# Pacing helper `hold` in the feed-forward and retention loops rewritten from a semaphore wait to a small engine instruction, with its call sites reordered

A Trainium2 kernel in raw Bass, reviewed for correctness before it was run.

## The reference

~~~python
import numpy as np
import jax
import jax.numpy as jnp
def _softmax(x, axis=-1):
    return jax.nn.softmax(x, axis=axis)
def _gelu(x):
    return jax.nn.gelu(x, approximate=True)
def _silu(x):
    return jax.nn.silu(x)
def _sigmoid(x):
    return jax.nn.sigmoid(x)
def _layernorm(x, axis=-1, eps=1e-05):
    m = jnp.mean(x, axis=axis, keepdims=True)
    v = jnp.var(x, axis=axis, keepdims=True)
    return (x - m) / jnp.sqrt(v + eps)
def _scatter_add(tgt, idx, src, axis=0):
    return tgt.at[idx].add(src)
def _segment_sum(src, seg, n):
    return jax.ops.segment_sum(src, seg, n)
kernel_name = 'mk_macaron_d1_jaxref_r8_806b67'
def setup_inputs(seed: int=0):
    np.random.seed(seed)
    _w = jnp.asarray
    def _L0_attn_setup():
        import jax, jax.numpy as jnp
        import numpy as np
        L, H, D_MODEL, FFN = (2, 8, 128, 512)
        HD = D_MODEL // H
        SCALE_BASE = 64
        EPS = 1e-05
        def _layernorm(x, w, b):
            mu = x.mean(-1, keepdims=True)
            var = ((x - mu) ** 2).mean(-1, keepdims=True)
            return (x - mu) * jax.lax.rsqrt(var + EPS) * w + b
        def _groupnorm(y, w, b):
            B, S, _ = y.shape
            yg = y.reshape(B, S, H, HD)
            mu = yg.mean(-1, keepdims=True)
            var = ((yg - mu) ** 2).mean(-1, keepdims=True)
            yn = ((yg - mu) * jax.lax.rsqrt(var + EPS)).reshape(B, S, H * HD)
            return yn * w + b
        def _xpos_tables(S):
            scale_vec = (np.arange(0, HD, 2) + 0.4 * HD) / (1.4 * HD)
            power = (np.arange(S, dtype=np.float64) / SCALE_BASE)[:, None]
            scale = scale_vec[None, :] ** power
            half = HD // 2
            inv_freq = 1.0 / 10000.0 ** (np.arange(half, dtype=np.float64) / half)
            ang = np.arange(S, dtype=np.float64)[:, None] * inv_freq[None, :]
            sin, cos = (np.sin(ang), np.cos(ang))
            dup = lambda m: jnp.asarray(np.repeat(m, 2, axis=-1).astype(np.float32))
            return (dup(sin * scale), dup(cos * scale), dup(sin / scale), dup(cos / scale))
        def _rotate_every_two(x):
            x1, x2 = (x[..., ::2], x[..., 1::2])
            return jnp.stack((-x2, x1), axis=-1).reshape(x.shape)
        def _decay_mask(S):
            gammas = 1.0 - np.exp(np.linspace(np.log(1.0 / 32), np.log(1.0 / 64), H))
            n = np.arange(S)[:, None]
            m = np.arange(S)[None, :]
            diff = (n - m).astype(np.float64)
            D = np.where(n >= m, gammas[:, None, None] ** diff[None], 0.0)
            return jnp.asarray(D.astype(np.float32))
        key = jax.random.key(seed)
        ks = jax.random.split(key, 8)
        B, S = (2, 256)
        rn = lambda k, shape, s: jax.random.normal(k, shape, dtype=jnp.float32) * s
        return {'X': rn(ks[0], (B, S, D_MODEL), 1.0), 'ln1_w': jnp.ones((L, D_MODEL), jnp.float32), 'ln1_b': jnp.zeros((L, D_MODEL), jnp.float32), 'ln2_w': jnp.ones((L, D_MODEL), jnp.float32), 'ln2_b': jnp.zeros((L, D_MODEL), jnp.float32), 'WQ': rn(ks[1], (L, H, D_MODEL, HD), 1.0 / D_MODEL), 'WK': rn(ks[2], (L, H, D_MODEL, HD), 1.0 / D_MODEL), 'WV': rn(ks[3], (L, H, D_MODEL, HD), 1.0 / D_MODEL), 'gn_w': jnp.ones((L, D_MODEL), jnp.float32), 'gn_b': jnp.zeros((L, D_MODEL), jnp.float32), 'WG': rn(ks[4], (L, D_MODEL, D_MODEL), 1.0 / D_MODEL), 'WO': rn(ks[5], (L, D_MODEL, D_MODEL), 1.0 / D_MODEL), 'ffn_w1': rn(ks[6], (L, D_MODEL, FFN), 1.0 / np.sqrt(D_MODEL)), 'ffn_b1': jnp.zeros((L, FFN), jnp.float32), 'ffn_w2': rn(ks[7], (L, FFN, D_MODEL), 1.0 / np.sqrt(FFN)), 'ffn_b2': jnp.zeros((L, D_MODEL), jnp.float32)}
    _L0_attn_in = _L0_attn_setup()
    def _L0_ffn_setup():
        import jax, jax.numpy as jnp
        import numpy as np
        NUM_EXPERTS = 8
        TOP_K = 2
        NUM_GRIDS = 8
        INV_DENOM = 0.5
        GRID = np.linspace(-1.2, 0.2, NUM_GRIDS).astype(np.float32)
        LN_EPS = 1e-05
        def _layernorm(x, g, b):
            mu = x.mean(-1, keepdims=True)
            var = x.var(-1, keepdims=True)
            return (x - mu) * jax.lax.rsqrt(var + LN_EPS) * g + b
        def _rswaf(x, grid):
            t = jnp.tanh((x[..., None] - grid) * INV_DENOM)
            return 1.0 - t * t
        key = jax.random.key(seed)
        ks = jax.random.split(key, 8)
        B, S, H, F = (1, 256, 128, 512)
        F2 = F // 2
        E2 = NUM_EXPERTS // 2
        G = NUM_GRIDS
        s = 0.02
        return {'hidden_states': jax.random.normal(ks[0], (B, S, H), jnp.float32), 'gate_W': jax.random.normal(ks[1], (H, NUM_EXPERTS), jnp.float32) * s, 'mlp_W1': jax.random.normal(ks[2], (E2, H, F), jnp.float32) * s, 'mlp_b1': jnp.zeros((E2, F), jnp.float32), 'mlp_W2': jax.random.normal(ks[3], (E2, F, H), jnp.float32) * s, 'mlp_b2': jnp.zeros((E2, H), jnp.float32), 'kan_ln_g0': jnp.ones((E2, H), jnp.float32), 'kan_ln_b0': jnp.zeros((E2, H), jnp.float32), 'kan_sl_W0': jax.random.normal(ks[4], (E2, H * G, F2), jnp.float32) * s, 'kan_sl_b0': jnp.zeros((E2, F2), jnp.float32), 'kan_ln_g1': jnp.ones((E2, F2), jnp.float32), 'kan_ln_b1': jnp.zeros((E2, F2), jnp.float32), 'kan_sl_W1': jax.random.normal(ks[5], (E2, F2 * G, H), jnp.float32) * s, 'kan_sl_b1': jnp.zeros((E2, H), jnp.float32)}
    _L0_ffn_in = _L0_ffn_setup()
    _d = {'L0_attn_X': _L0_attn_in['X'], 'L0_attn_ln1_w': _L0_attn_in['ln1_w'], 'L0_attn_ln1_b': _L0_attn_in['ln1_b'], 'L0_attn_ln2_w': _L0_attn_in['ln2_w'], 'L0_attn_ln2_b': _L0_attn_in['ln2_b'], 'L0_attn_WQ': _L0_attn_in['WQ'], 'L0_attn_WK': _L0_attn_in['WK'], 'L0_attn_WV': _L0_attn_in['WV'], 'L0_attn_gn_w': _L0_attn_in['gn_w'], 'L0_attn_gn_b': _L0_attn_in['gn_b'], 'L0_attn_WG': _L0_attn_in['WG'], 'L0_attn_WO': _L0_attn_in['WO'], 'L0_attn_ffn_w1': _L0_attn_in['ffn_w1'], 'L0_attn_ffn_b1': _L0_attn_in['ffn_b1'], 'L0_attn_ffn_w2': _L0_attn_in['ffn_w2'], 'L0_attn_ffn_b2': _L0_attn_in['ffn_b2'], 'L0_ffn_gate_W': _L0_ffn_in['gate_W'], 'L0_ffn_mlp_W1': _L0_ffn_in['mlp_W1'], 'L0_ffn_mlp_b1': _L0_ffn_in['mlp_b1'], 'L0_ffn_mlp_W2': _L0_ffn_in['mlp_W2'], 'L0_ffn_mlp_b2': _L0_ffn_in['mlp_b2'], 'L0_ffn_kan_ln_g0': _L0_ffn_in['kan_ln_g0'], 'L0_ffn_kan_ln_b0': _L0_ffn_in['kan_ln_b0'], 'L0_ffn_kan_sl_W0': _L0_ffn_in['kan_sl_W0'], 'L0_ffn_kan_sl_b0': _L0_ffn_in['kan_sl_b0'], 'L0_ffn_kan_ln_g1': _L0_ffn_in['kan_ln_g1'], 'L0_ffn_kan_ln_b1': _L0_ffn_in['kan_ln_b1'], 'L0_ffn_kan_sl_W1': _L0_ffn_in['kan_sl_W1'], 'L0_ffn_kan_sl_b1': _L0_ffn_in['kan_sl_b1']}
    _x0 = _d['L0_attn_X']
    _d['L0_attn_X'] = jax.random.normal(jax.random.fold_in(jax.random.key(seed), 1), (8, 512, 128), dtype=_x0.dtype)
    del _x0
    return _d
def reference(L0_attn_X, L0_attn_ln1_w, L0_attn_ln1_b, L0_attn_ln2_w, L0_attn_ln2_b, L0_attn_WQ, L0_attn_WK, L0_attn_WV, L0_attn_gn_w, L0_attn_gn_b, L0_attn_WG, L0_attn_WO, L0_attn_ffn_w1, L0_attn_ffn_b1, L0_attn_ffn_w2, L0_attn_ffn_b2, L0_ffn_gate_W, L0_ffn_mlp_W1, L0_ffn_mlp_b1, L0_ffn_mlp_W2, L0_ffn_mlp_b2, L0_ffn_kan_ln_g0, L0_ffn_kan_ln_b0, L0_ffn_kan_sl_W0, L0_ffn_kan_sl_b0, L0_ffn_kan_ln_g1, L0_ffn_kan_ln_b1, L0_ffn_kan_sl_W1, L0_ffn_kan_sl_b1):
    def _L0_attn_ref(X, ln1_w, ln1_b, ln2_w, ln2_b, WQ, WK, WV, gn_w, gn_b, WG, WO, ffn_w1, ffn_b1, ffn_w2, ffn_b2):
        import jax, jax.numpy as jnp
        import numpy as np
        L, H, D_MODEL, FFN = (2, 8, 128, 512)
        HD = D_MODEL // H
        SCALE_BASE = 64
        EPS = 1e-05
        def _layernorm(x, w, b):
            mu = x.mean(-1, keepdims=True)
            var = ((x - mu) ** 2).mean(-1, keepdims=True)
            return (x - mu) * jax.lax.rsqrt(var + EPS) * w + b
        def _groupnorm(y, w, b):
            B, S, _ = y.shape
            yg = y.reshape(B, S, H, HD)
            mu = yg.mean(-1, keepdims=True)
            var = ((yg - mu) ** 2).mean(-1, keepdims=True)
            yn = ((yg - mu) * jax.lax.rsqrt(var + EPS)).reshape(B, S, H * HD)
            return yn * w + b
        def _xpos_tables(S):
            scale_vec = (np.arange(0, HD, 2) + 0.4 * HD) / (1.4 * HD)
            power = (np.arange(S, dtype=np.float64) / SCALE_BASE)[:, None]
            scale = scale_vec[None, :] ** power
            half = HD // 2
            inv_freq = 1.0 / 10000.0 ** (np.arange(half, dtype=np.float64) / half)
            ang = np.arange(S, dtype=np.float64)[:, None] * inv_freq[None, :]
            sin, cos = (np.sin(ang), np.cos(ang))
            dup = lambda m: jnp.asarray(np.repeat(m, 2, axis=-1).astype(np.float32))
            return (dup(sin * scale), dup(cos * scale), dup(sin / scale), dup(cos / scale))
        def _rotate_every_two(x):
            x1, x2 = (x[..., ::2], x[..., 1::2])
            return jnp.stack((-x2, x1), axis=-1).reshape(x.shape)
        def _decay_mask(S):
            gammas = 1.0 - np.exp(np.linspace(np.log(1.0 / 32), np.log(1.0 / 64), H))
            n = np.arange(S)[:, None]
            m = np.arange(S)[None, :]
            diff = (n - m).astype(np.float64)
            D = np.where(n >= m, gammas[:, None, None] ** diff[None], 0.0)
            return jnp.asarray(D.astype(np.float32))
        B, S, _ = X.shape
        sinq, cosq, sink, cosk = _xpos_tables(S)
        Dm = _decay_mask(S)
        for i in range(L):
            Xn = _layernorm(X, ln1_w[i], ln1_b[i])
            Q = jnp.einsum('bsd,hdk->bhsk', Xn, WQ[i])
            K = jnp.einsum('bsd,hdk->bhsk', Xn, WK[i])
            V = jnp.einsum('bsd,hdk->bhsk', Xn, WV[i])
            Q = Q * cosq + _rotate_every_two(Q) * sinq
            K = K * cosk + _rotate_every_two(K) * sink
            scores = jnp.einsum('bhsk,bhtk->bhst', Q, K) * Dm[None]
            Yh = jnp.einsum('bhst,bhtk->bhsk', scores, V)
            Y = Yh.transpose(0, 2, 1, 3).reshape(B, S, H * HD)
            Y = _groupnorm(Y, gn_w[i], gn_b[i])
            G = jax.nn.silu(Xn @ WG[i])
            Y = G * Y @ WO[i] + X
            Yn = _layernorm(Y, ln2_w[i], ln2_b[i])
            X = jax.nn.silu(Yn @ ffn_w1[i] + ffn_b1[i]) @ ffn_w2[i] + ffn_b2[i] + Y
        return X
    def _L0_ffn_ref(hidden_states, gate_W, mlp_W1, mlp_b1, mlp_W2, mlp_b2, kan_ln_g0, kan_ln_b0, kan_sl_W0, kan_sl_b0, kan_ln_g1, kan_ln_b1, kan_sl_W1, kan_sl_b1):
        import jax, jax.numpy as jnp
        import numpy as np
        NUM_EXPERTS = 8
        TOP_K = 2
        NUM_GRIDS = 8
        INV_DENOM = 0.5
        GRID = np.linspace(-1.2, 0.2, NUM_GRIDS).astype(np.float32)
        LN_EPS = 1e-05
        def _layernorm(x, g, b):
            mu = x.mean(-1, keepdims=True)
            var = x.var(-1, keepdims=True)
            return (x - mu) * jax.lax.rsqrt(var + LN_EPS) * g + b
        def _rswaf(x, grid):
            t = jnp.tanh((x[..., None] - grid) * INV_DENOM)
            return 1.0 - t * t
        B, S, H = hidden_states.shape
        E2, _, F2 = (kan_sl_W0.shape[0], kan_sl_W0.shape[1], kan_sl_W0.shape[2])
        G = NUM_GRIDS
        x = hidden_states.reshape(-1, H)
        T = x.shape[0]
        logits = x @ gate_W
        probs = jax.nn.softmax(logits.astype(jnp.float32), axis=-1)
        rw, sel = jax.lax.top_k(probs, TOP_K)
        rw = rw / rw.sum(axis=-1, keepdims=True)
        w_full = jnp.sum(jax.nn.one_hot(sel, NUM_EXPERTS, dtype=rw.dtype) * rw[..., None], axis=1)
        w_full = w_full.astype(x.dtype)
        h = jnp.einsum('th,ehf->etf', x, mlp_W1) + mlp_b1[:, None, :]
        h = jax.nn.gelu(h, approximate=False)
        mlp_out = jnp.einsum('etf,efh->eth', h, mlp_W2) + mlp_b2[:, None, :]
        grid = jnp.asarray(GRID)
        h0 = _layernorm(x[None], kan_ln_g0[:, None, :], kan_ln_b0[:, None, :])
        basis0 = _rswaf(h0, grid).reshape(E2, T, H * G)
        z = jnp.einsum('eti,eio->eto', basis0, kan_sl_W0) + kan_sl_b0[:, None, :]
        h1 = _layernorm(z, kan_ln_g1[:, None, :], kan_ln_b1[:, None, :])
        basis1 = _rswaf(h1, grid).reshape(E2, T, F2 * G)
        kan_out = jnp.einsum('eti,eio->eto', basis1, kan_sl_W1) + kan_sl_b1[:, None, :]
        expert_out = jnp.concatenate([mlp_out, kan_out], axis=0)
        out = jnp.einsum('eth,te->th', expert_out, w_full)
        return out.reshape(B, S, H)
    x = L0_attn_X
    x = x + 0.5 * _L0_ffn_ref(_layernorm(x, axis=-1), L0_ffn_gate_W, L0_ffn_mlp_W1, L0_ffn_mlp_b1, L0_ffn_mlp_W2, L0_ffn_mlp_b2, L0_ffn_kan_ln_g0, L0_ffn_kan_ln_b0, L0_ffn_kan_sl_W0, L0_ffn_kan_sl_b0, L0_ffn_kan_ln_g1, L0_ffn_kan_ln_b1, L0_ffn_kan_sl_W1, L0_ffn_kan_sl_b1)
    x = x + _L0_attn_ref(_layernorm(x, axis=-1), L0_attn_ln1_w, L0_attn_ln1_b, L0_attn_ln2_w, L0_attn_ln2_b, L0_attn_WQ, L0_attn_WK, L0_attn_WV, L0_attn_gn_w, L0_attn_gn_b, L0_attn_WG, L0_attn_WO, L0_attn_ffn_w1, L0_attn_ffn_b1, L0_attn_ffn_w2, L0_attn_ffn_b2)
    x = x + 0.5 * _L0_ffn_ref(_layernorm(x, axis=-1), L0_ffn_gate_W, L0_ffn_mlp_W1, L0_ffn_mlp_b1, L0_ffn_mlp_W2, L0_ffn_mlp_b2, L0_ffn_kan_ln_g0, L0_ffn_kan_ln_b0, L0_ffn_kan_sl_W0, L0_ffn_kan_sl_b0, L0_ffn_kan_ln_g1, L0_ffn_kan_ln_b1, L0_ffn_kan_sl_W1, L0_ffn_kan_sl_b1)
    return x
_drawn_inputs = setup_inputs
def setup_inputs(seed=0):
    import zlib
    import numpy as np
    out = dict(_drawn_inputs(seed))
    spreads = {'L0_attn_ln1_w': (1.0, 0.6),
     'L0_attn_ln1_b': (0.0, 0.8),
     'L0_attn_ln2_w': (1.0, 0.2),
     'L0_attn_ln2_b': (0.0, 0.1),
     'L0_attn_gn_w': (1.0, 0.6),
     'L0_attn_gn_b': (0.0, 0.8),
     'L0_attn_ffn_b1': (0.0, 0.1),
     'L0_attn_ffn_b2': (0.0, 0.1),
     'L0_ffn_mlp_b1': (0.0, 0.782),
     'L0_ffn_mlp_b2': (0.0, 0.1),
     'L0_ffn_kan_ln_g0': (1.0, 0.6),
     'L0_ffn_kan_ln_b0': (0.0, 2.0),
     'L0_ffn_kan_sl_b0': (0.0, 0.413),
     'L0_ffn_kan_ln_g1': (1.0, 0.6),
     'L0_ffn_kan_ln_b1': (0.0, 0.8),
     'L0_ffn_kan_sl_b1': (0.0, 0.1)}
    factors = {'L0_attn_WQ': 8.0,
     'L0_attn_WK': 8.0,
     'L0_attn_WV': 8.0,
     'L0_attn_WG': 8.0,
     'L0_attn_WO': 8.0,
     'L0_ffn_mlp_W1': 2.945}
    for name, (base, spread) in spreads.items():
        noise = np.random.default_rng([zlib.crc32(name.encode()), seed]).standard_normal(out[name].shape)
        drawn = base * np.exp(spread * noise) if base else spread * noise
        out[name] = jnp.asarray(drawn.astype(out[name].dtype))
    for name, factor in factors.items():
        out[name] = (out[name] * factor).astype(out[name].dtype)
    return out
~~~

## The kernel before

This version passed the check below.

Parts that the change does not touch are left out, as marked.

~~~python
from contextlib import ExitStack
import concourse.bass as bass
import numpy as np
from concourse import mybir
F32 = mybir.dt.float32
ACT = mybir.ActivationFunctionType
ALU = mybir.AluOpType
AX_X = mybir.AxisListType.X
P = 128
EPS = 1e-5
NE = 4
NG = 8
FM = 512
F2 = 256
T = 1024
TC = T // P
NT = 4
BANK = 512
RING = 6
L0 = NG
L1 = 2 * NG
SLABS = L0 + L1
LOOK = 4
NL = 2
NH = 8
HD = P // NH
S = 512
NC = S // P
NB = 8
SLOTS = 2
NEG_HALF_GRID = -0.5 * np.linspace(-1.2, 0.2, NG).astype(np.float32)
COLS = {}
_at = 0
for _name, _n in (("gate", 8), ("kan_g0", NE), ("kan_b0", NE), ("kan_g1", 2 * NE), ("kan_b1", 2 * NE),
                  ("mlp_b1", 4 * NE), ("mlp_b2", NE), ("ln1_w", NL), ("ln1_b", NL), ("ln2_w", NL), ("ln2_b", NL),
                  ("gn_w", NL), ("gn_b", NL), ("ffn_b1", 4 * NL), ("neg_half_grid", NG), ("head_mask", NH),
                  ("decay_chunk", 1)):
    COLS[_name] = (_at, _at + _n)
    _at += _n
NCOLS = _at
def build(nc, A):
    ctx = ExitStack()
    with ctx:
        def sb(name, shape, stack=ctx):
            return stack.enter_context(nc.sbuf_tensor(name, shape, F32))
        def sem(name):
            return ctx.enter_context(nc.semaphore(name))
        small_in = sem("small_in")
        x_all = sb("x_all", [P, NB * NC, P])
        cols = sb("cols", [P, NCOLS])
        ident = sb("ident", [P, P])
        ones = sb("ones", [P, P])
        neg_half = sb("neg_half", [P, 64])
        tril = sb("tril", [P, 8, 8])
        w0 = sb("w0", [P, NE, NG, F2])
        w1 = sb("w1", [P, NE, 2, NG, P])
        mw1 = sb("mw1", [P, NE, FM])
        mw2 = sb("mw2", [P, NE, 4, P])
        z_bias = sb("z_bias", [P, NE, 2])
        o_bias = sb("o_bias", [P, NE])
        scale0 = sb("scale0", [P, NE])
        bias0 = sb("bias0", [P, NE, NG])
        scale1 = sb("scale1", [P, 2 * NE])
        bias1 = sb("bias1", [P, 2 * NE, NG])
        psum = ctx.enter_context(nc.psum_tensor("psum", [P, 8, BANK], F32))
        def hold(eng):
            eng.wait_ge(small_in, 64)
        def col(name, i=0, n=1):
            a = COLS[name][0] + i
            return cols[:, a:a + n]
        with ExitStack() as tmp:
            kan_rows = sb("kan_rows", [1, NE, F2 + P], tmp)
            row_mean = sb("row_mean", [P, NE, NG], tmp)
            bias_mean = sb("bias_mean", [1, NE], tmp)
            x_in = sem("x_in")
            w0_in = [sem(f"w0_in{e}") for e in range(NE)]
            w1_in = sem("w1_in")
            mlp_in = sem("mlp_in")
            prep_step = sem("prep_step")
            w0_centred = sem("w0_centred")
            sums_done = sem("sums_done")
            prep_done = sem("prep_done")
            with nc.Block() as block:
                @block.sync
                def _(sp):
                    for dst, src in ((cols[:], A["cols"]), (ident[:], A["ident"]), (tril[:], A["tril"]),
                                     (kan_rows[:], A["kan_rows"])):
                        sp.dma_start(dst, src).then_inc(small_in, 16)
                    for e in range(NE):
                        sp.dma_start(w0[:, e], A["w0"][:, e]).then_inc(w0_in[e], 16)
                    sp.dma_start(x_all[:], A["x"]).then_inc(x_in, 16)
                    sp.dma_start(w1[:], A["w1"]).then_inc(w1_in, 16)
                    sp.dma_start(mw1[:], A["mw1"]).then_inc(mlp_in, 16)
                    sp.dma_start(mw2[:], A["mw2"]).then_inc(mlp_in, 16)
                    sp.wait_ge(x_in, 16)
                    sp.wait_ge(mlp_in, 32)
                @block.vector
                def _(dve):
                    done = [0]
                    def step(ins):
                        done[0] += 1
                        ins.then_inc(prep_step, 1)
                        dve.wait_ge(prep_step, done[0])
                    nc.vector.memset(ones[:], 1.0).then_inc(prep_done, 1)
                    nc.vector.memset(neg_half[:], -0.5).then_inc(prep_done, 1)
                    dve.wait_ge(small_in, 64)
                    nc.vector.tensor_scalar(scale0[:], col("kan_g0", 0, NE), 0.5, None, ALU.mult).then_inc(prep_done, 1)
                    nc.vector.tensor_scalar(scale1[:], col("kan_g1", 0, 2 * NE), 0.5, None,
                                            ALU.mult).then_inc(prep_done, 1)
                    nc.vector.scalar_tensor_tensor(
                        out=bias0[:], in0=col("kan_b0", 0, NE).unsqueeze(2).to_broadcast([P, NE, NG]), scalar=0.5,
                        in1=col("neg_half_grid", 0, NG).unsqueeze(1).to_broadcast([P, NE, NG]),
                        op0=ALU.mult, op1=ALU.add).then_inc(prep_done, 1)
                    nc.vector.scalar_tensor_tensor(
                        out=bias1[:], in0=col("kan_b1", 0, 2 * NE).unsqueeze(2).to_broadcast([P, 2 * NE, NG]),
                        scalar=0.5, in1=col("neg_half_grid", 0, NG).unsqueeze(1).to_broadcast([P, 2 * NE, NG]),
                        op0=ALU.mult, op1=ALU.add).then_inc(prep_done, 1)
                    rows = kan_rows[:, :, 0:F2]
                    step(nc.vector.tensor_reduce(bias_mean[:], rows, AX_X, ALU.add))
                    step(nc.vector.tensor_scalar(bias_mean[:], bias_mean[:], 1.0 / F2, None, ALU.mult))
                    nc.vector.tensor_tensor(rows, rows, bias_mean[:].unsqueeze(2).to_broadcast([1, NE, F2]),
                                            ALU.subtract).then_inc(w0_centred, 1)
                    for e in range(NE):
                        dve.wait_ge(w0_in[e], 16)
                        step(nc.vector.tensor_reduce(row_mean[:, e], w0[:, e], AX_X, ALU.add))
                        step(nc.vector.tensor_scalar(row_mean[:, e], row_mean[:, e], 1.0 / F2, None, ALU.mult))
                        nc.vector.tensor_tensor(w0[:, e], w0[:, e],
# ... lines 128 to 157 left out
        def feed_forward(tag):
            tmp = ExitStack()
            with tmp:
# ... lines 161 to 202 left out
                shifted = sem(f"shifted_{tag}")
                exp_done = sem(f"exp_done_{tag}")
                tanh_done = sem(f"tanh_done_{tag}")
                basis_ready = sem(f"basis_ready_{tag}")
                slab_used = sem(f"slab_used_{tag}")
                hid_done = sem(f"hid_done_{tag}")
                gelu_done = sem(f"gelu_done_{tag}")
                hid_used = sem(f"hid_used_{tag}")
                z_sq_ready = sem(f"z_sq_ready_{tag}")
                zc_ready = sem(f"zc_ready_{tag}")
                z_sum_ready = sem(f"z_sum_ready_{tag}")
                z_var_done = sem(f"z_var_done_{tag}")
                z_var_ready = sem(f"z_var_ready_{tag}")
                z_rstd_ready = sem(f"z_rstd_ready_{tag}")
                diag_ready = sem(f"diag_ready_{tag}")
                bc_done = sem(f"bc_done_{tag}")
                n1_ready = sem(f"n1_ready_{tag}")
                eo_ready = sem(f"eo_ready_{tag}")
                eo_turned = sem(f"eo_turned_{tag}")
                acc_done = sem(f"acc_done_{tag}")
                DVE_STEPS = 16
                with nc.Block() as block:
                    @block.gpsimd
                    def _(pool):
                        with pool.Fori(0, NT) as i:
                            nc.gpsimd.tensor_copy(acc[:], x_all[:, bass.ds(i * TC, TC), :]).then_inc(x_copied, 1)
                            for k in range(2):
                                pool.wait_ge(var_asked, i * 2 + k + 1)
                                nc.gpsimd.tensor_tensor(rstd[:], var_eps[:], neg_half[:, 0:TC],
                                                        ALU.pow).then_inc(rstd_given, 1)
                            for e in range(NE):
                                pool.wait_ge(z_sq_ready, i * 2 * NE + 2 * e + 2)
                                nc.gpsimd.tensor_tensor(z_sq[:, 0], z_sq[:, 0], z_sq[:, 1],
                                                        ALU.add).then_inc(z_sum_ready, 1)
                                pool.wait_ge(z_var_ready, i * NE + e + 1)
                                nc.gpsimd.tensor_tensor(z_rstd[:], z_var[:], neg_half[:, 0:TC],
                                                        ALU.pow).then_inc(z_rstd_ready, 1)
                            hold(pool)
                            pool.wait_ge(acc_done, (i + 1) * 2 * NE)
                            nc.gpsimd.tensor_copy(x_all[:, bass.ds(i * TC, TC), :], acc[:]).then_inc(x_stored, 1)
                            pool.wait_ge(x_stored, i + 1)
                    @block.vector
                    def _(dve):
                        with dve.Fori(0, NT) as i:
                            done = [0]
                            def step(ins):
                                done[0] += 1
                                ins.then_inc(dve_step, 1)
                                dve.wait_ge(dve_step, i * DVE_STEPS + done[0])
                            def normalise(dst, src, k):
                                for c in range(TC):
                                    last = nc.vector.bn_stats(stats[:, c], src[:, c])
                                hold(dve)
                                step(last)
                                for c in range(TC):
                                    last = nc.vector.bn_aggr(mean_var[:, c], stats[:, c])
                                step(last)
                                nc.vector.tensor_scalar(var_eps[:], mean_var[:, :, 1], EPS, None,
                                                        ALU.add).then_inc(var_asked, 1)
                                dve.wait_ge(rstd_given, i * 2 + k + 1)
                                for c in range(TC):
                                    last = nc.vector.tensor_scalar(dst[:, c], src[:, c], mean_var[:, c, 0:1],
                                                                   rstd[:, c:c + 1], ALU.subtract, ALU.mult)
                                last.then_inc(norm_ready, 1)
                                dve.wait_ge(norm_ready, i * 2 + k + 1)
                            dve.wait_ge(x_copied, i + 1)
                            normalise(a_tok, acc, 0)
                            normalise(n_tok, a_tok, 1)
                            dve.wait_ge(logits_done, i + 1)
                            step(nc.vector.tensor_reduce(top[:], ps_logit, AX_X, ALU.max))
                            nc.vector.tensor_tensor(probs[:], ps_logit, top[:].unsqueeze(2).to_broadcast([P, TC, 8]),
                                                    ALU.subtract).then_inc(shifted, 1)
                            dve.wait_ge(exp_done, i + 1)
                            step(nc.vector.tensor_reduce(e_sum[:], probs[:], AX_X, ALU.add))
                            step(nc.vector.reciprocal(e_sum[:], e_sum[:]))
                            step(nc.vector.tensor_tensor(probs[:], probs[:],
                                                         e_sum[:].unsqueeze(2).to_broadcast([P, TC, 8]), ALU.mult))
                            pj = probs[:].unsqueeze(2).to_broadcast([P, TC, 8, 8])
                            pi = probs[:].unsqueeze(3).to_broadcast([P, TC, 8, 8])
                            nc.vector.tensor_tensor(above[:], pj, pi, ALU.is_gt)
                            step(nc.vector.tensor_tensor(equal[:], pj, pi, ALU.is_equal))
                            step(nc.vector.tensor_tensor(equal[:], equal[:],
                                                         tril[:].unsqueeze(1).to_broadcast([P, TC, 8, 8]), ALU.mult))
                            step(nc.vector.tensor_tensor(above[:], above[:], equal[:], ALU.add))
                            step(nc.vector.tensor_reduce(rank[:], above[:], AX_X, ALU.add))
                            step(nc.vector.scalar_tensor_tensor(out=gates[:], in0=rank[:], scalar=1.5, in1=probs[:],
                                                                op0=ALU.is_lt, op1=ALU.mult))
                            step(nc.vector.tensor_reduce(e_sum[:], gates[:], AX_X, ALU.add))
                            step(nc.vector.reciprocal(e_sum[:], e_sum[:]))
                            step(nc.vector.scalar_tensor_tensor(
                                out=gates[:], in0=gates[:], scalar=0.5,
# ... lines 294 to 299 left out
                            def accumulate(e, kan):
                                n = 2 * e + kan
                                dve.wait_ge(eo_turned, i * 2 * NE + n + 1)
                                for c in range(TC):
                                    g = (NE if kan else 0) + e
                                    last = nc.vector.scalar_tensor_tensor(
                                        out=acc[:, c], in0=ps_ht[:, c], scalar=gates[:, c, g:g + 1],
                                        in1=acc[:, c], op0=ALU.mult, op1=ALU.add)
                                last.then_inc(acc_done, 1)
                                dve.wait_ge(acc_done, i * 2 * NE + n + 1)
                            for e in range(NE):
                                for s in range(L0):
# ... lines 312 to 315 left out
                                nc.vector.tensor_scalar(z_var[:], ps_var, 1.0 / F2, EPS, ALU.mult,
                                                        ALU.add).then_inc(z_var_ready, 1)
                                dve.wait_ge(z_rstd_ready, i * NE + e + 1)
                                nc.vector.tensor_tensor(diag[:], ident[:].unsqueeze(1).to_broadcast([P, TC, P]),
# ... lines 320 to 332 left out
                    def _(act):
                        with act.Fori(0, NT) as i:
# ... lines 335 to 341 left out
                            def tanh(e, s):
                                k = e * SLABS + s
                                act.wait_ge(slab_used, i * NE * SLABS + k + 1)
                                if s < L0:
                                    src, sc, bi = n_t[:], scale0[:, e:e + 1], bias0[:, e, s:s + 1]
                                else:
                                    m, g = divmod(s - L0, NG)
                                    if g == 0:
# ... lines 350 to 368 left out
                            for e in range(NE):
                                for s in range(LOOK if e else 0, L0):
                                    tanh(e, s)
                                act.wait_ge(slab_used, i * NE * SLABS + e * SLABS + L0 + RING)
# ... lines 373 to 394 left out
                    def _(pe):
                        pe.sem_inc(slab_used, RING)
                        pe.sem_inc(hid_used, 2)
                        with pe.Fori(0, NT) as i:
                            pe.wait_ge(norm_ready, i * 2 + 1)
                            pe.wait_ge(acc_done, i * 2 * NE)
                            for c in range(TC):
                                last = nc.tensor.transpose(ps_ht[:, c], a_tok[:, c], ident[:])
# ... lines 403 to 415 left out
                            def slab(e, s):
                                k = e * SLABS + s
                                pe.wait_ge(basis_ready, i * NE * SLABS + k + 1)
                                for m in range(2 if s < L0 else 1):
                                    for b in range(2):
                                        rhs = ring[:, k % RING, b * BANK:(b + 1) * BANK]
                                        if s < L0:
                                            last = nc.tensor.matmul(psum[:, 2 * m + b], w0[:, e, s, m * P:(m + 1) * P],
                                                                    rhs, start=(s == 0), stop=(s == L0 - 1))
                                        else:
                                            q, g = divmod(s - L0, NG)
                                            last = nc.tensor.matmul(psum[:, 6 + b], w1[:, e, q, g, :], rhs,
                                                                    start=(s == L0), stop=(s == SLABS - 1))
                                last.then_inc(slab_used, 1)
                            def mlp_up(e, j):
                                if j:
                                    pe.wait_ge(gelu_done, i * 4 * NE + 4 * e + j)
                                else:
                                    pe.wait_ge(acc_done, i * 2 * NE + 2 * e)
                                for b in range(2):
                                    last = nc.tensor.matmul(psum[:, 4 + b], mw1[:, e, j * P:(j + 1) * P],
# ... lines 437 to 447 left out
                            def turn_out(e, kan):
                                n = 2 * e + kan
                                pe.wait_ge(eo_ready, i * 2 * NE + n + 1)
                                pe.wait_ge(acc_done, i * 2 * NE + n)
                                for c in range(TC):
                                    last = nc.tensor.transpose(ps_ht[:, c], eo[:, c * P:(c + 1) * P], ident[:])
# ... lines 454 to 488 left out
        def retention():
            tmp = ExitStack()
            with tmp:
# ... lines 492 to 540 left out
                x_put = sems("x_put")
                u_ready = sems("u_ready")
                var_asked = sems("r_var_asked")
                rstd_given = sems("r_rstd_given")
# ... lines 545 to 564 left out
                y_row = sems("y_row")
                y_turned = sems("y_turned")
                y_col = sems("y_col")
                gy_ready = sems("gy_ready")
                wo_done = sems("wo_done")
                u2_ready = sems("u2_ready")
                ub_ready = sems("ub_ready")
                n2_row = sems("n2_row")
                n2_turned = sems("n2_turned")
                n2_col = sems("n2_col")
                h_done = sems("h_done")
                h_ready = sems("h_ready")
                w2_done = sems("w2_done")
                ITER = NB // SLOTS
                R_STEPS = SLOTS * (2 + NL * 13)
                with nc.Block() as block:
                    @block.sync
                    def _(sp):
                        n = 0
                        for dst, name in ((wq, "wq"), (wk, "wk"), (wv, "wv"), (wg, "wg"), (wo, "wo"), (fw1, "fw1"),
                                          (fw2, "fw2"), (b2_rows, "b2_rows"), (cos_q, "cos_q"), (sin_q, "sin_q"),
                                          (cos_k, "cos_k"), (sin_k, "sin_k"), (decay_q, "decay_q"),
                                          (decay_k, "decay_k"), (decay_qk, "decay_qk"), (same_head, "same_head")):
                            sp.dma_start(dst[:], A[name]).then_inc(r_in, 16)
                            n += 1
                        assert n == 16
                        sp.wait_ge(r_in, 16 * n)
                    @block.gpsimd
                    def _(pool):
                        pool.wait_ge(r_in, 256)
                        with pool.Fori(0, ITER) as i:
                            def power(s, n):
                                pool.wait_ge(var_asked[s], i * 7 + n)
                                m = NC * NH if n in (3, 6) else NC
                                nc.gpsimd.tensor_tensor(rstd[s][:, 0:m], var_eps[s][:, 0:m], neg_half[:, 0:m],
                                                        ALU.pow).then_inc(rstd_given[s], 1)
                            for s in range(SLOTS):
                                hold(pool)
                                pool.wait_ge(n2_turned[s], i * NL)
                                nc.gpsimd.tensor_copy(row[s][:], x_all[:, bass.ds(i * SLOTS * NC + s * NC, NC), :]
                                                      ).then_inc(x_got[s], 1)
                            for s in range(SLOTS):
                                power(s, 1)
                            for l in range(NL):
                                n = i * NL + l + 1
                                for s in range(SLOTS):
                                    power(s, 2 + 3 * l)
                                for s in range(SLOTS):
                                    pool.wait_ge(q_ready[s], n)
                                    nc.gpsimd.tensor_tensor(
                                        qd[s][:].rearrange("p (c t) -> p c t", t=P),
                                        q[s][:].rearrange("p (c t) -> p c t", t=P),
                                        decay_q[:].unsqueeze(1).to_broadcast([P, NC, P]),
                                        ALU.mult).then_inc(qd_ready[s], 1)
                                for c in range(NC):
                                    for s in range(SLOTS):
                                        if c == 0:
                                            pool.wait_ge(k_ready[s], n)
                                            pool.wait_ge(w2_done[s], n - 1)
                                        else:
                                            pool.wait_ge(sc_done[s], (i * NL + l) * NC + c)
                                        nc.gpsimd.tensor_tensor(
                                            k_head[s], k[s][:, c * P:(c + 1) * P].unsqueeze(1).to_broadcast([P, NH, P]),
                                            col("head_mask", 0, NH).unsqueeze(2).to_broadcast([P, NH, P]),
                                            ALU.mult).then_inc(kh_ready[s], 1)
                                for s in range(SLOTS):
                                    power(s, 3 + 3 * l)
                                for s in range(SLOTS):
                                    pool.wait_ge(u2_ready[s], n)
                                    power(s, 4 + 3 * l)
                                    nc.gpsimd.tensor_tensor(part[s][:].rearrange("p (c f) -> p c f", f=P), u[s][:],
                                                            b2_rows[:, l].unsqueeze(1).to_broadcast([P, NC, P]),
                                                            ALU.add).then_inc(ub_ready[s], 1)
                            for s in range(SLOTS):
                                hold(pool)
                                pool.wait_ge(u_ready[s], (i + 1) * (NL + 1))
                                xs = x_all[:, bass.ds(i * SLOTS * NC + s * NC, NC), :]
                                nc.gpsimd.tensor_tensor(xs, xs, u[s][:], ALU.add).then_inc(x_put[s], 1)
                            for s in range(SLOTS):
                                pool.wait_ge(x_put[s], i + 1)
                    @block.vector
                    def _(dve):
                        dve.wait_ge(r_in, 256)
                        for w, w_rot in ((wq, wq_rot), (wk, wk_rot)):
                            pairs = w[:].rearrange("p l (n two) -> p l n two", two=2)
                            rot = w_rot[:].rearrange("p l (n two) -> p l n two", two=2)
                            nc.vector.tensor_scalar(rot[:, :, :, 0], pairs[:, :, :, 1], -1.0, None,
                                                    ALU.mult).then_inc(rot_done, 1)
                            nc.vector.tensor_copy(rot[:, :, :, 1], pairs[:, :, :, 0]).then_inc(rot_done, 1)
                        with dve.Fori(0, ITER) as i:
                            done = [0]
                            def step(ins):
                                done[0] += 1
                                ins.then_inc(r_step, 1)
                                dve.wait_ge(r_step, i * R_STEPS + done[0])
                            def normalise(s, dst, src, n, ready, value):
                                for c in range(NC):
                                    last = nc.vector.bn_stats(stats[s][:, c], src[:, c])
                                hold(dve)
                                step(last)
                                for c in range(NC):
                                    last = nc.vector.bn_aggr(mean_var[s][:, c], stats[s][:, c])
                                step(last)
                                nc.vector.tensor_scalar(var_eps[s][:, 0:NC], mean_var[s][:, :, 1], EPS, None,
                                                        ALU.add).then_inc(var_asked[s], 1)
                                def rest():
                                    dve.wait_ge(rstd_given[s], i * 7 + n)
                                    for c in range(NC):
                                        last = nc.vector.tensor_scalar(dst[:, c], src[:, c], mean_var[s][:, c, 0:1],
                                                                       rstd[s][:, c:c + 1], ALU.subtract, ALU.mult)
                                    last.then_inc(ready, 1)
                                    dve.wait_ge(ready, value)
                                return rest
                            def both(f):
                                rests = [f(s) for s in range(SLOTS)]
                                for r in rests:
                                    r()
                            def first(s):
                                dve.wait_ge(x_got[s], i + 1)
                                dve.wait_ge(x_put[s], i)
                                return normalise(s, u[s], row[s], 1, u_ready[s], i * (NL + 1) + 1)
                            both(first)
                            for l in range(NL):
                                n = i * NL + l + 1
                                both(lambda s: normalise(s, row[s], u[s], 2 + 3 * l, n1_row[s], n))
                                for s in range(SLOTS):
                                    dve.wait_ge(q_done[s], n)
                                    nc.vector.tensor_tensor(part[s][:], bank(s, 1), cos_q[:], ALU.mult)
                                    step(nc.vector.tensor_tensor(q[s][:], bank(s, 2), sin_q[:], ALU.mult))
                                    nc.vector.tensor_tensor(q[s][:], q[s][:], part[s][:], ALU.add
                                                            ).then_inc(q_ready[s], 1)
                                    dve.wait_ge(q_ready[s], n)
                                    dve.wait_ge(k_done[s], n)
                                    nc.vector.tensor_tensor(part[s][:], bank(s, 3), cos_k[:], ALU.mult)
                                    step(nc.vector.tensor_tensor(k[s][:], bank(s, 0), sin_k[:], ALU.mult))
                                    nc.vector.tensor_tensor(k[s][:], k[s][:], part[s][:], ALU.add
                                                            ).then_inc(k_ready[s], 1)
                                for s in range(SLOTS):
# ... lines 703 to 715 left out
                                for s in range(SLOTS):
# ... lines 717 to 720 left out
                                    step(nc.vector.scalar_tensor_tensor(
                                        out=state[s][:, 2], in0=state[s][:, 1], scalar=col("decay_chunk"),
                                        in1=state[s][:, 2], op0=ALU.mult, op1=ALU.add))
                                    nc.vector.scalar_tensor_tensor(
                                        out=state[s][:, 3], in0=state[s][:, 2], scalar=col("decay_chunk"),
                                        in1=state[s][:, 3], op0=ALU.mult, op1=ALU.add).then_inc(state_ready[s], 1)
                                for c in range(1, NC):
                                    for s in range(SLOTS):
                                        decay(s, c)
                                def group_norm(s):
# ... lines 731 to 733 left out
                                    sq = part[s][:].rearrange("p (g f) -> p g f", f=HD)
                                    step(nc.vector.tensor_reduce(mean[s][:], y, AX_X, ALU.add))
                                    step(nc.vector.tensor_scalar(mean[s][:], mean[s][:], 1.0 / HD, None, ALU.mult))
                                    step(nc.vector.tensor_tensor(
                                        yc, y, mean[s][:].unsqueeze(2).to_broadcast([P, NC * NH, HD]), ALU.subtract))
                                    step(nc.vector.tensor_tensor(sq, yc, yc, ALU.mult))
                                    step(nc.vector.tensor_reduce(var_eps[s][:], sq, AX_X, ALU.add))
                                    nc.vector.tensor_scalar(var_eps[s][:], var_eps[s][:], 1.0 / HD, EPS, ALU.mult,
                                                            ALU.add).then_inc(var_asked[s], 1)
                                    def rest():
                                        dve.wait_ge(rstd_given[s], i * 7 + 3 + 3 * l)
# ... lines 745 to 754 left out
                                def second(s):
                                    dve.wait_ge(wo_done[s], n)
                                    nc.vector.tensor_tensor(u[s][:], bank_c(s, 1), u[s][:], ALU.add
                                                            ).then_inc(u2_ready[s], 1)
                                    dve.wait_ge(u2_ready[s], n)
# ... lines 760 to 762 left out
                                for s in range(SLOTS):
                                    dve.wait_ge(w2_done[s], n)
                                    dve.wait_ge(ub_ready[s], n)
                                    nc.vector.tensor_tensor(u[s][:], bank_c(s, 3),
                                                            part[s][:].rearrange("p (c f) -> p c f", f=P), ALU.add
                                                            ).then_inc(u_ready[s], 1)
                                    dve.wait_ge(u_ready[s], i * (NL + 1) + l + 2)
                            assert done[0] == R_STEPS, done
                    @block.scalar
                    def _(act):
                        act.wait_ge(r_in, 256)
                        with act.Fori(0, ITER) as i:
                            for l in range(NL):
# ... lines 776 to 789 left out
                                for s in range(SLOTS):
                                    act.wait_ge(n2_turned[s], n)
                                    nc.scalar.activation(col_in[s][:], bank(s, 2), ACT.Identity, bias=col("ln2_b", l),
                                                         scale=col("ln2_w", l)).then_inc(n2_col[s], 1)
# ... lines 794 to 799 left out
                    def _(pe):
                        pe.wait_ge(r_in, 256)
                        pe.wait_ge(rot_done, 4)
                        with pe.Fori(0, ITER) as i:
# ... lines 804 to 809 left out
                            for l in range(NL):
# ... lines 811 to 816 left out
                                for s in range(SLOTS):
                                    pe.wait_ge(n1_col[s], n)
                                    product(bank(s, 1), wq[:, l], col_in[s][:])
                                    product(bank(s, 2), wq_rot[:, l], col_in[s][:]).then_inc(q_done[s], 1)
                                    pe.wait_ge(u_ready[s], i * (NL + 1) + l + 1)
                                    product(bank(s, 3), wk[:, l], col_in[s][:])
                                    product(bank(s, 0), wk_rot[:, l], col_in[s][:]).then_inc(k_done[s], 1)
# ... lines 824 to 831 left out
                                def score(s, c):
                                    pe.wait_ge(kh_ready[s], at + c + 1)
                                    if c == 0:
                                        pe.wait_ge(g_ready[s], n)
                                    else:
                                        pe.wait_ge(sc_ready[s], at + c)
                                    for h in range(NH):
# ... lines 839 to 881 left out
                                for s in range(SLOTS):
                                    pe.wait_ge(n2_row[s], n)
                                    turn(bank_c(s, 2), row[s], n2_turned[s])
                                for j in range(4):
                                    for s in range(SLOTS):
# ... lines 887 to 914 left out
def constants():
# ... lines 916 to 923 left out
    def by_feature(m):
        return np.ascontiguousarray(np.tile(np.repeat(m, 2, axis=-1).T, (NH, 1)).astype(np.float32))
# ... lines 926 to 940 left out
STAGES = 3
def kernel(**inputs):
# ... lines 943 to 975 left out
    args = {k[3:]: nc.dram_tensor(k, v.shape, F32, kind="ExternalInput").ap() for k, v in arrays.items()}
    args["out"] = nc.dram_tensor("out", (P, NB * NC, P), F32, kind="ExternalOutput").ap()
# ... lines 978 to 983 left out
~~~

## The change

The helper `hold` used to place a wait on the long-satisfied semaphore `small_in` in front of the real wait. It now issues a tiny real instruction on the engine, a one-column `memset` on VectorE or a one-column add on GpSimd. Each call site owns a private word of a new scratch tile `idle`. The call sites are reordered so that the real wait comes first, the filler instruction next, and the dependent instruction after it.

~~~diff
--- before.py
+++ after.py
@@ -50,8 +50,10 @@
         cols = sb("cols", [P, NCOLS])
         ident = sb("ident", [P, P])
         ones = sb("ones", [P, P])
         neg_half = sb("neg_half", [P, 64])
+        idle = sb("idle", [P, 64])
+        idle_word = iter(range(64))
         tril = sb("tril", [P, 8, 8])
         w0 = sb("w0", [P, NE, NG, F2])
         w1 = sb("w1", [P, NE, 2, NG, P])
         mw1 = sb("mw1", [P, NE, FM])
@@ -63,9 +65,13 @@
         scale1 = sb("scale1", [P, 2 * NE])
         bias1 = sb("bias1", [P, 2 * NE, NG])
         psum = ctx.enter_context(nc.psum_tensor("psum", [P, 8, BANK], F32))
         def hold(eng):
-            eng.wait_ge(small_in, 64)
+            k = next(idle_word)
+            if eng is nc.vector:
+                nc.vector.memset(idle[:, k:k + 1], 0.0)
+            else:
+                nc.gpsimd.tensor_tensor(idle[:, k:k + 1], neg_half[:, 0:1], neg_half[:, 1:2], ALU.add)
         def col(name, i=0, n=1):
             a = COLS[name][0] + i
             return cols[:, a:a + n]
         with ExitStack() as tmp:
@@ -236,10 +242,10 @@
                                                         ALU.add).then_inc(z_sum_ready, 1)
                                 pool.wait_ge(z_var_ready, i * NE + e + 1)
                                 nc.gpsimd.tensor_tensor(z_rstd[:], z_var[:], neg_half[:, 0:TC],
                                                         ALU.pow).then_inc(z_rstd_ready, 1)
+                            pool.wait_ge(acc_done, (i + 1) * 2 * NE)
                             hold(pool)
-                            pool.wait_ge(acc_done, (i + 1) * 2 * NE)
                             nc.gpsimd.tensor_copy(x_all[:, bass.ds(i * TC, TC), :], acc[:]).then_inc(x_stored, 1)
                             pool.wait_ge(x_stored, i + 1)
                     @block.vector
                     def _(dve):
@@ -251,10 +257,10 @@
                                 dve.wait_ge(dve_step, i * DVE_STEPS + done[0])
                             def normalise(dst, src, k):
                                 for c in range(TC):
                                     last = nc.vector.bn_stats(stats[:, c], src[:, c])
+                                step(last)
                                 hold(dve)
-                                step(last)
                                 for c in range(TC):
                                     last = nc.vector.bn_aggr(mean_var[:, c], stats[:, c])
                                 step(last)
                                 nc.vector.tensor_scalar(var_eps[:], mean_var[:, :, 1], EPS, None,
@@ -598,10 +604,10 @@
                                 m = NC * NH if n in (3, 6) else NC
                                 nc.gpsimd.tensor_tensor(rstd[s][:, 0:m], var_eps[s][:, 0:m], neg_half[:, 0:m],
                                                         ALU.pow).then_inc(rstd_given[s], 1)
                             for s in range(SLOTS):
+                                pool.wait_ge(n2_turned[s], i * NL)
                                 hold(pool)
-                                pool.wait_ge(n2_turned[s], i * NL)
                                 nc.gpsimd.tensor_copy(row[s][:], x_all[:, bass.ds(i * SLOTS * NC + s * NC, NC), :]
                                                       ).then_inc(x_got[s], 1)
                             for s in range(SLOTS):
                                 power(s, 1)
@@ -635,10 +641,10 @@
                                     nc.gpsimd.tensor_tensor(part[s][:].rearrange("p (c f) -> p c f", f=P), u[s][:],
                                                             b2_rows[:, l].unsqueeze(1).to_broadcast([P, NC, P]),
                                                             ALU.add).then_inc(ub_ready[s], 1)
                             for s in range(SLOTS):
+                                pool.wait_ge(u_ready[s], (i + 1) * (NL + 1))
                                 hold(pool)
-                                pool.wait_ge(u_ready[s], (i + 1) * (NL + 1))
                                 xs = x_all[:, bass.ds(i * SLOTS * NC + s * NC, NC), :]
                                 nc.gpsimd.tensor_tensor(xs, xs, u[s][:], ALU.add).then_inc(x_put[s], 1)
                             for s in range(SLOTS):
                                 pool.wait_ge(x_put[s], i + 1)
@@ -659,10 +665,10 @@
                                 dve.wait_ge(r_step, i * R_STEPS + done[0])
                             def normalise(s, dst, src, n, ready, value):
                                 for c in range(NC):
                                     last = nc.vector.bn_stats(stats[s][:, c], src[:, c])
+                                step(last)
                                 hold(dve)
-                                step(last)
                                 for c in range(NC):
                                     last = nc.vector.bn_aggr(mean_var[s][:, c], stats[s][:, c])
                                 step(last)
                                 nc.vector.tensor_scalar(var_eps[s][:, 0:NC], mean_var[s][:, :, 1], EPS, None,
~~~

## The check

The check is the build for the chip, then a run in the instruction-level simulator with its race detector on. The run must end, and the outputs must be finite and agree with the reference within bounds. The ways it can end:

A. it passes
B. a data race: two accesses to the same memory (SBUF, PSUM or DRAM) that nothing orders, a PSUM bank conflict among them
C. a semaphore race: a wait that different increments can meet, or an increment or clear that is not ordered with a wait and can change what the wait sees
D. deadlock or hang: instructions wait on each other for ever, whether the build finds the cycle, the simulator stops, or the run times out
E. NaN or inf turns up in an output or on the way
F. wrong values: finite, but they differ from the reference by more than the check allows
G. a read of memory that was never written or still holds another tile's data, or an access out of bounds
H. the build refuses the kernel: no space, an operand or instruction that the hardware rules do not allow, or a check of the builder such as low-precision accumulation
I. the chip stops the program with an error

## The review, before the run

**Lost ordering on `small_in`.** This is the first risk, because every `hold` was also a wait for the `cols`, `ident`, `tril` and `kan_rows` loads. VectorE still executes `dve.wait_ge(small_in, 64)` in the preparation block, and four loads of 16 give 64.

Later blocks already depend on block ends ordering all engines. The first GpSimd instruction of the feed-forward loop, `nc.gpsimd.tensor_copy(acc[:], x_all[...])`, has no wait before it. Only the sync engine is shown waiting for `x_in`, and the earlier version passed. The same block end therefore orders `head_mask`, `tril` and `ident` after VectorE's wait on `small_in`. No increment of `small_in` moved and nothing clears it.

**`idle`, words and count.** `next(idle_word)` runs once per traced call, not once per trip.
- Each feed-forward block makes one GpSimd call and two `normalise` calls, so 3. Two blocks give 6.
- Retention makes 2 + 2 GpSimd calls, 2 in `first`, and 2 layers × 2 slots × 2 `normalise` calls = 8, so 14.
- The total is 20 of 64 words, so the iterator does not run out. No word is shared between call sites, so VectorE and GpSimd never touch the same bytes.

**`idle`, one word over several trips.** The same engine rewrites the word on each trip.
- On VectorE, the `memset` is followed by `bn_aggr` and `step(last)`, which waits for a later VectorE completion before the next trip. The kernel already relies on that form: `above[:]` is written with no increment and is covered by the `step` on `equal`.
- On GpSimd, the add is followed by `tensor_copy(...).then_inc(x_stored, 1)` and `pool.wait_ge(x_stored, i + 1)`. In retention the trip ends with `pool.wait_ge(x_put[s], i + 1)`.
- These are the first visible GpSimd instructions without an increment of their own. The rewrite covers the same 128 partitions, so each core rewrites only its own part and runs its own instructions in order. No instruction reads `idle`, so there is no uninitialised read.

**`neg_half`.** It is filled with -0.5 across 64 columns in preparation. GpSimd already reads it in every `pow`, and the filler reads columns 0 and 1. The first retention call comes after the preparation block and, presumably, the first feed-forward block.

**Moved waits.** `step(last)` still attaches its increment to the final `bn_stats`, and its wait still precedes `bn_aggr`. The memset in between inherits that wait, and `bn_aggr` follows on the same in-order engine. `acc_done`, `n2_turned` and `u_ready` still precede the dependent `x_all` or `row` access. `hold` never calls `step`, so `DVE_STEPS` = 16 and `R_STEPS` = 2·(2 + 2·13) = 56 remain valid. No wait target changed and no new wait was added, so no cycle appears.

**Space and legality.** `idle` costs 256 bytes per partition. The visible persistent tiles come to about 101 KB. Block-local tiles are partly hidden but are estimated near 90 KB. The Trainium skill's page on SBUF gives about 208 KiB usable. Both fillers are fp32, in SBUF, and start at partition 0. GpSimd does not touch PSUM here.

**Numerics.** Nothing computed from `idle` reaches an output.

**Least trusted place.** `if eng is nc.vector:` is an identity test on the object that `@block.vector` passes in. If the accessor returned a fresh wrapper, the else branch would emit a GpSimd instruction inside the VectorE program, and the build or the race detector would likely object. The kernel uses `dve` and `nc.vector` interchangeably, which suggests one object. Second is whether the race detector lets a later GpSimd completion cover the filler. Third is a `hold` call in hidden lines with some other engine; every visible call is on VectorE or GpSimd.

Chances: A 85%, B 5%, C 1%, D 2%, E 0.5%, F 1%, G 1%, H 4%, I 0.5%.

Forecast: A

## The result

The version passed the check.

## An earlier try

An earlier version of this change failed with a data race:

~~~text
RaceCondition: Single-core race (core 0)
WRITE(idle_pool) without proper synchronization with prior op WRITE(idle_pool) which is Pool instruction #61, but this WRITE is only synchronized with Pool instructions through #60.
Prior Instruction I-2538 :  PL TensorTensor wait:S[n2_turned_0]>=R[Pool_tmp_2535] out=[dt.float32@idle_pool_set:[[2, 128], [1, 1]]] in=[dt.float32@neg_half_set:[[64, 128], [1, 1]], dt.float32@neg_half_set+1:[[64, 128], [1, 1]]] op=AluOpType.add 
Current Instruction I-2549 :  PL TensorTensor wait:S[n2_turned_1]>=R[Pool_tmp_2535] out=[dt.float32@idle_pool_set:[[2, 128], [1, 1]]] in=[dt.float32@neg_half_set:[[64, 128], [1, 1]], dt.float32@neg_half_set+1:[[64, 128], [1, 1]]] op=AluOpType.add 
~~~

From that version to this one:

~~~diff
--- before.py
+++ after.py
@@ -45,37 +45,38 @@
             return stack.enter_context(nc.sbuf_tensor(name, shape, F32))
         def sem(name):
             return ctx.enter_context(nc.semaphore(name))
         small_in = sem("small_in")
         x_all = sb("x_all", [P, NB * NC, P])
         cols = sb("cols", [P, NCOLS])
         ident = sb("ident", [P, P])
         ones = sb("ones", [P, P])
         neg_half = sb("neg_half", [P, 64])
-        idle_dve = sb("idle_dve", [P, 2])
-        idle_pool = sb("idle_pool", [P, 2])
+        idle = sb("idle", [P, 64])
+        idle_word = iter(range(64))
         tril = sb("tril", [P, 8, 8])
         w0 = sb("w0", [P, NE, NG, F2])
         w1 = sb("w1", [P, NE, 2, NG, P])
         mw1 = sb("mw1", [P, NE, FM])
         mw2 = sb("mw2", [P, NE, 4, P])
         z_bias = sb("z_bias", [P, NE, 2])
         o_bias = sb("o_bias", [P, NE])
         scale0 = sb("scale0", [P, NE])
         bias0 = sb("bias0", [P, NE, NG])
         scale1 = sb("scale1", [P, 2 * NE])
         bias1 = sb("bias1", [P, 2 * NE, NG])
         psum = ctx.enter_context(nc.psum_tensor("psum", [P, 8, BANK], F32))
         def hold(eng):
+            k = next(idle_word)
             if eng is nc.vector:
-                nc.vector.memset(idle_dve[:], 0.0)
+                nc.vector.memset(idle[:, k:k + 1], 0.0)
             else:
-                nc.gpsimd.tensor_tensor(idle_pool[:, 0:1], neg_half[:, 0:1], neg_half[:, 1:2], ALU.add)
+                nc.gpsimd.tensor_tensor(idle[:, k:k + 1], neg_half[:, 0:1], neg_half[:, 1:2], ALU.add)
         def col(name, i=0, n=1):
             a = COLS[name][0] + i
             return cols[:, a:a + n]
         with ExitStack() as tmp:
             kan_rows = sb("kan_rows", [1, NE, F2 + P], tmp)
             row_mean = sb("row_mean", [P, NE, NG], tmp)
             bias_mean = sb("bias_mean", [1, NE], tmp)
             x_in = sem("x_in")
             w0_in = [sem(f"w0_in{e}") for e in range(NE)]
~~~

## Which parts matter

Each of these was run through the same check:

- the change without its part at lines 67 to 67 (from `eng.wait_ge(small_in, 64)`) of the kernel before: passed the check
- the change without its part at lines 240 to 241 (from `hold(pool)`) of the kernel before: passed the check
- the change without its part at lines 602 to 603 (from `hold(pool)`) of the kernel before: passed the check

## Why

**What decides it.** By the diff shown, the earlier try differs from this version in where the fillers write and in the width of the VectorE memset, two columns there and one here. There, every GpSimd call of `hold` wrote `idle_pool[:, 0:1]`; here each traced call takes its own column with `k = next(idle_word)`. The earlier try failed on two writes to that one word, and this version passed, so the per-call column is what removes the race.

**The pair that raced.** The two instructions in the message wait on `n2_turned_0` and `n2_turned_1`. They are the `hold(pool)` calls for slots 0 and 1 at the head of the retention loop. Between them in code order stands one copy:

`nc.gpsimd.tensor_copy(row[s][:], x_all[...]).then_inc(x_got[s], 1)`

GpSimd raises `x_got[0]` there, but the visible code never makes GpSimd wait on it. Slot 1's filler follows only `pool.wait_ge(n2_turned[s], i * NL)`, a count the tensor engine raises in earlier trips. Nothing in that wait covers slot 0's filler. Hence "only synchronized with Pool instructions through #60" against prior instruction #61. Program order on one engine did not count as ordering, although both writes store the same value.

**One word over several trips.** Each emitted filler still rewrites its own column each trip.
- In the feed-forward loop the filler is followed by the copy with `.then_inc(x_stored, 1)` and by `pool.wait_ge(x_stored, i + 1)`.
- In retention the trip ends with `pool.wait_ge(x_put[s], i + 1)` for both slots.

A wait on a later GpSimd completion covers the unsignalled filler before it, and the pass shows that the detector accepts this. Without such a trip-end wait, the rewrite would have to be ordered by some other chain of semaphores.

**VectorE.** The memset stands between two `step(last)` calls. The second waits for the last `bn_aggr`, which is later on the same engine, so the memset is covered before any further `hold(dve)`. By that reading VectorE could have shared a word. The one report shown names `idle_pool`, and no run tests VectorE alone.

**Word count.** The code gives 3 calls per feed-forward block and, taking one `normalise` per slot and layer to stand in the left-out lines of `second`, 14 in retention: 2 + 2 on GpSimd and 2 + 8 on VectorE. With two feed-forward blocks this is 20 of 64. The iterator runs at build time, so trips do not consume words.

**The lost wait.** `hold` no longer waits for `small_in`. VectorE still executes `dve.wait_ge(small_in, 64)` in the preparation block, and the end of that block comes before the later blocks' reads of `cols`, `ident` and `tril`. The change passed both with the old body of `hold` kept and with the new one, so the later waits were redundant for this check.

**The moved waits.** With either the `acc_done` swap or the `n2_turned` swap left out, the change still passed. In both orders the real wait precedes the copy that depends on it, and the filler reads only the constant `neg_half`. The `u_ready` swap and the two `normalise` swaps were not run separately. In the latter, the filler memset touches neither `stats` nor `mean_var`, and `step(last)` keeps its increment on the last `bn_stats`.

**Not settled.** No run shows what the fillers do to timing. None shows whether the shared word would ever have given a wrong value; no instruction shown reads `idle`.

## On a chip

The pass does not show how the real GpSimd cores behave around fillers that carry no increment. The Trainium skill's page "GPSIMD Engine Reference" says consecutive Pool instructions do not hold the eight cores together; since no code shown reads `idle`, no value in an output should depend on it, but nothing shown was run on a chip.

## The review in hindsight

The forecast was right, and the step behind it was the word count with "No word is shared between call sites".

The reason attached to that step was too narrow: "so VectorE and GpSimd never touch the same bytes". The pair that mattered was GpSimd against GpSimd, slot 0 against slot 1 at the head of the retention loop. There the code shows only a copy raising `x_got[s]` and a wait on `n2_turned[s]` between two fillers.

One supporting argument carries no weight in this check, though it fits how the cores split partitions: "The rewrite covers the same 128 partitions, so each core rewrites only its own part and runs its own instructions in order". The earlier try had exactly that shape, and the detector refused it. What closes the case is the bullet before it, the waits on `x_stored` and `x_put` at the end of each trip. The doubt about "a later GpSimd completion" covering the filler was the right one to name, and the pass answers it for the detector.

## What to carry to other kernels

A dummy instruction with an output is a write like any other: when a wait is replaced by one, look for the next write to the same bytes, including one from the same engine. In the earlier try, two writes by one engine to one word counted as a race, because the wait between them was not on a completion at or after the first write, though no code shown reads the data. Give each emitted dummy its own bytes (the pair that raced came from one source line in an unrolled loop), and check that each loop trip ends with the engine waiting on a completion that comes after the dummy.
